# Transformer blocks with latent attention, routed experts and windowed local attention

A Trainium2 kernel in Tile, and a series of changes to it. Each change is traced through the code, then its result is given.

The kernel handles 4096 rows as 32 tiles of 128 rows, in 8 groups of four, through three sections with their own tile pools; the middle section runs its two layers as 16 groups and 64 tiles. Within a section each stage is a lane of weighted steps, and `in_turn` merges the lanes by sorting the midpoints of the steps, which fixes the code order. TensorE fills PSUM banks of tags `s`, `tp` and `acc`, ScalarE and VectorE empty them, GpSimd does elementwise work on SBUF, and DMAs on the sync queue load and store. Tile places all semaphores, while `tc.manual_schedule(engines=ordered)` keeps TensorE, VectorE, ScalarE and GpSimd in code order. In the middle section `project_tile` fills the four-tile buffer `x1` of a group, and `forward` shifts, normalizes, widens into `u` and narrows back into `G`.

## The inputs

The reference program's inputs, by name, type and shape:

~~~text
L0_attn_x: float32 [2, 2048, 256]
L0_attn_qkv_w: float32 [256, 768]
L0_attn_qkv_b: float32 [768]
L0_attn_rq_w: float32 [256, 64]
L0_attn_rq_b: float32 [64]
L0_attn_rkv_w: float32 [256, 128]
L0_attn_rkv_b: float32 [128]
L0_attn_rout_w: float32 [64, 256]
L0_attn_rout_b: float32 [256]
L0_attn_out_w: float32 [256, 256]
L0_attn_out_b: float32 [256]
L0_attn_gl_w: float32 [16, 1]
L0_attn_gr_w: float32 [16, 1]
L0_ffn_Wr: float32 [8, 256]
L0_ffn_W1: float32 [8, 256, 1024]
L0_ffn_b1: float32 [8, 1024]
L0_ffn_Wo: float32 [1024, 256]
L0_ffn_bo: float32 [256]
L0_ffn_gamma: float32 [256]
L0_ffn_beta: float32 [256]
L1_attn_ln1_g: float32 [256]
L1_attn_ln1_b: float32 [256]
L1_attn_w_qkv: float32 [256, 768]
L1_attn_b_qkv: float32 [768]
L1_attn_w_out: float32 [256, 256]
L1_attn_b_out: float32 [256]
L1_attn_ln2_g: float32 [256]
L1_attn_ln2_b: float32 [256]
L1_attn_w1: float32 [256, 1024]
L1_attn_b1: float32 [1024]
L1_attn_w2: float32 [1024, 256]
L1_attn_b2: float32 [256]
L1_ffn_wqkv: float32 [2, 256, 1536]
L1_ffn_q_scale: float32 [2, 64]
L1_ffn_k_scale: float32 [2, 64]
L1_ffn_wo: float32 [2, 512, 256]
L1_ffn_ln_g: float32 [2, 256]
L1_ffn_ln_b: float32 [2, 256]
L1_ffn_w1: float32 [2, 256, 1364]
L1_ffn_b1: float32 [2, 1364]
L1_ffn_w2: float32 [2, 682, 256]
L1_ffn_b2: float32 [2, 256]
~~~

## The kernel

This version passes the check below. Parts that the changes do not touch are left out, as marked.

~~~python
from contextlib import ExitStack
import concourse.bass as bass
import concourse.tile as tile
from concourse import mybir
from concourse._compat import with_exitstack
F32 = mybir.dt.float32
AF = mybir.ActivationFunctionType
ALU = mybir.AluOpType
AX = mybir.AxisListType
P = 128
B, S, D = 2, 2048, 256
NT = B * S // P
TPB = S // P
GT = 4
GW = GT * P
NG = NT // GT
GPB = NG // B
E, FF = 8, 1024
I32 = mybir.dt.int32
FT = NT + E - 1
DH, INNER, HID = 64, 512, 682
HC = 6
BIG = 1e30
CAP = 1e29
@with_exitstack
def kernel_body(ctx: ExitStack, tc: tile.TileContext, io: dict, col: dict):
    nc = tc.nc
    ordered = {e.engine for e in (nc.tensor, nc.vector, nc.scalar, nc.gpsimd)}
    PS = bass.MemoryType.PSUM
    def sb(pool, shape, tag, bufs=None):
        kw = {} if bufs is None else {"bufs": bufs}
        return pool.tile(list(shape), F32, name=tag, tag=tag, **kw)
    const = ctx.enter_context(tc.tile_pool(name="const", bufs=1, side="left"))
    ps = ctx.enter_context(tc.tile_pool(name="ps", bufs=2, space=PS))
    def bank(tag):
        return ps.tile([P, 512], F32, name=tag, tag=tag, bufs=4 if tag == "s" else 2)
# ... lines 37 to 44 left out
    def cc(name, i=0, p=P):
        return cols[0:p, col[name] + i : col[name] + i + 1]
    rmem = ctx.enter_context(tc.tile_pool(name="rmem", bufs=1, space=bass.MemoryType.DRAM))
    rows_r, rows_s = (
        rmem.tile([B * S, D], F32, name=n).rearrange("(n p) d -> p n d", p=P) for n in ("rows_r", "rows_s")
    )
    ysort = rmem.tile([FT * P, D], F32, name="ysort")
    ati = const.tile([P, NT], I32, name="ati", tag="ati")
# ... lines 53 to 57 left out
    def bc(ap, axis, shape):
        return ap.unsqueeze(axis).to_broadcast(list(shape))
# ... lines 60 to 68 left out
    def normalize(out, in_, mv, rs, i):
        nc.vector.tensor_scalar(out, in_, mv[:, i, 0:1], rs[:, i : i + 1], ALU.subtract, ALU.mult)
    def in_turn(*lanes):
        order = []
        for i, (a, b, lane) in enumerate(lanes):
            total, at = sum(w for w, _ in lane), 0.0
            for w, do in lane:
                order.append((a + (b - a) * (at + w / 2) / total, i, len(order), do))
                at += w
        for _, _, _, do in sorted(order, key=lambda x: x[:3]):
            do()
    def soften(pr, sc, mask, mn):
        nc.vector.tensor_tensor_reduce(pr, sc, mask, 1.0, CAP, ALU.add, ALU.min, mn)
    def weigh16(pool, q, kT, bi, nk, mask, strips, zs, blk):
        banks = [bank("s") for _ in strips]
        k0 = P + 64 * (bi - nk + 1)
# ... lines 85 to 137 left out
    def sums():
        return [bank("acc").rearrange("p (b q) -> p b q", q=P) for _ in range(2)]
# ... lines 140 to 159 left out
    def project_q(hT, w, q, bq, c):
# ... lines 161 to 166 left out
        nc.vector.tensor_scalar(q[:, c, :, 1, :], m3, cc("odd"), bo[:, c : c + 1], ALU.mult, ALU.add)
    def project_k(hT, w, kT, bk, c):
        mm = bank("s")
        for k in range(2):
# ... lines 171 to 224 left out
    with ExitStack() as l0_ctx, tc.manual_schedule(engines=ordered):
        def pool(name, bufs, side, ctx=l0_ctx):
            return ctx.enter_context(tc.tile_pool(name=name, bufs=bufs, side=side))
        dram = l0_ctx.enter_context(tc.tile_pool(name="dram", bufs=1, space=bass.MemoryType.DRAM))
# ... lines 229 to 231 left out
        exi = l0.tile([P, FT], I32, name="exi", tag="exi")
        xsort = dram.tile([FT * P, D], F32, name="xsort")
# ... lines 234 to 285 left out
            def turn(c):
                tp = bank("tp")
                for t in range(GT):
                    nc.tensor.transpose(tp[:, t * P : (t + 1) * P], xg[:, t, c * P : (c + 1) * P], ident)
                copy(c, xT[:, c, :], tp)
# ... lines 291 to 315 left out
            def two(shape, tag):
                return [sb(xp, shape, f"{tag}{i}") for i in range(2)]
# ... lines 318 to 378 left out
        def open_experts():
            x_ctx.close()
            pm.append(pool("pm", 1, "right"))
# ... lines 382 to 458 left out
        groups, values, zss, accs, scores, turns, outs = {}, {}, {}, {}, {}, {}, {}
        def head(g):
            d = groups[g] = {}
            gi = g % GPB
# ... lines 463 to 516 left out
            lane += [(1, lambda c=c: project_q(xT, wqkv, d["q"], (bqe, bqo), c)) for c in range(2)]
            lane += [(1, lambda c=c: project_k(xT, wqkv, d["kT"], "a_bk", c)) for c in range(2)]
            return lane + [(1, latent_queries), (1, latent_keys)]
        def project_values(n):
# ... lines 521 to 574 left out
        def split(i):
            n, j = divmod(i, 4)
            return n, j // 2, ((0, 1), (2, 3))[j % 2], min(3, 2 * (n % TPB) + j // 2 + 1)
        def score(i):
            n, blk, strips, nk = split(i)
            if i % 4 == 0:
                zss[n] = sb(pa, [P, 2, 2, 4], "zs", 3)
            d = groups[n // GT]
            scores[i] = weigh16(pa, d["q"], d["kT"], 2 * (n % GT) + blk, nk, mask_a[blk], strips, zss[n], blk)
        def turn(i):
            turns[i] = turned(pa, scores.pop(i))
# ... lines 586 to 589 left out
        def latent_out(n):
# ... lines 591 to 616 left out
            return take, spread
        def finish(n):
            d = outs[n]
            def take():
                acc = accs.pop(n)
                d["aT"] = sums_out(pa, acc)
                zs = zss[n]
                nc.vector.tensor_scalar(zs, zs, 1e-30, None, ALU.max)
                nc.vector.reciprocal(zs, zs)
            def divide():
                d["o"] = divided(pa, d["aT"], zss.pop(n))
            lo = lambda: d["o"].rearrange("p b v s d -> p (b v s) d")
            def weigh():
                d["g1"] = sb(pa, [P, 16, 16], "g1")
                nc.gpsimd.tensor_tensor(d["g1"], lo(), bc(gl, 1, [P, 16, 16]), ALU.mult)
                nc.gpsimd.tensor_tensor(d["g1"], d["g1"], d["g2"], ALU.add)
                nc.gpsimd.tensor_tensor(lo(), lo(), d["rem"], ALU.subtract)
            def gate():
                d["gate"] = sb(pa, [P, 16], "gate")
                nc.vector.tensor_reduce(d["gate"], d["g1"], AX.X, ALU.add)
                nc.scalar.activation(d["gate"], d["gate"], AF.Exp, scale=-1.0)
            def mix():
                nc.vector.tensor_scalar(d["gate"], d["gate"], 1.0, None, ALU.add)
                nc.vector.reciprocal(d["gate"], d["gate"])
                nc.vector.tensor_tensor(lo(), lo(), bc(d["gate"], 2, [P, 16, 16]), ALU.mult)
                nc.gpsimd.tensor_tensor(lo(), lo(), d["rem"], ALU.add)
            def back():
                d["oT"] = turned_out(pa, d["o"].rearrange("p b v s d -> p b (v s d)"))
            def out():
                s = sb(pa, [P, D], "s")
                nc.vector.tensor_tensor(s, times_out(d["oT"], outw), bout, ALU.add)
                nc.sync.dma_start(rows_s[:, n, :], s)
                del outs[n]
            return [take, divide, weigh, gate, mix, back, out]
        def attention(g):
            lane = []
            none = lambda: None
            for n in range(GT * g, GT * (g + 1)):
                take, divide, weigh, gate, mix, back, out = finish(n - 1) if n else [none] * 7
                take_latent, spread = latent_out(n)
                ahead = [none] * 4
                if n + 1 < NT:
                    ahead = [lambda f=f, n=n: f(n + 1) for f in (weigh_latent, scale_latent, turn_latent, project_values)]
                among = [
                    [[take], [divide, lambda n=n: total_latent(n)], [weigh]],
                    [[take_latent], [gate], []],
                    [[mix, spread], [ahead[0]], [back]],
                    [[ahead[3], ahead[1]], [out], [ahead[2]]],
                ]
                for j in range(4):
                    i = 4 * n + j
                    lane += [(1, lambda i=i: turn(i))] + [(0.3, f) for f in among[j][0]]
                    if i + 1 < 4 * NT:
                        lane.append((1, lambda i=i: score(i + 1)))
                    lane += [(0.3, f) for f in among[j][1]] + [(1, lambda i=i: total(i))]
                    lane += [(0.3, f) for f in among[j][2]]
            return lane
        in_turn((0, 1, prep(0)), (0.5, 1.5, prep(1)), (0.9, 1.8, head(0)))
        project_values(0)
        weigh_latent(0)
        score(0)
        scale_latent(0)
        turn_latent(0)
        flow = experts()
        shares = [0, 0, 0.36, 1, 1, 1, 1, 0.85]
        weight = sum(w for w, _ in flow) / sum(shares)
        sends = [(1, lambda t=t: send(t)) for t in range(NT)]
        for g in range(NG):
            lanes = [(0, 1, attention(g))]
            if g < NG - 1:
                lanes.append((0.05, 0.75, head(g + 1)))
            if g == 0:
                lanes += [(0.3 * k, 0.3 * k + 0.35, prep(2 + k)) for k in range(3)]
            if g == 1:
                lanes += [(0.16 * k, 0.16 * k + 0.25, prep(5 + k)) for k in range(3)]
                lanes += [(0.6, 0.68, route()), (0.7, 1, sends[0:11])]
            if g == 2:
                lanes.append((0, 0.56, sends[11:]))
                lanes.append((0.57, 0.62, [(1, open_experts)] + [(1, lambda i=i: expert_load(i)) for i in range(2)]))
            share, due = [], weight * shares[g]
            while flow and (due > 0 or g == NG - 1):
                due -= flow[0][0]
                share.append(flow.pop(0))
            if share:
                lanes.append((1 - shares[g] if g == 2 else 0, shares[g] if g == NG - 1 else 1, share))
            in_turn(*lanes)
        for step in finish(NT - 1):
            step()
    wd = ctx.enter_context(tc.tile_pool(name="wd", bufs=1, side="left"))
    gres = ctx.enter_context(tc.tile_pool(name="gres", bufs=1, side="right"))
    G = sb(gres, [P, NT, D], "G")
    with tc.tile_pool(name="pd", bufs=2, side="left") as pd, tc.manual_schedule(engines=ordered):
        NR, NM = 2 * NG, 2 * NT
        wqkv, wo, w1, w2 = {}, {}, {}, {}
        def load_wqkv(l):
            wqkv[l] = sb(wd, [P, 2, 3 * INNER], "d_wqkv")
            nc.sync.dma_start(wqkv[l], io["L1_ffn_wqkv"][l].rearrange("(k p) n -> p k n", p=P))
        def load_wo(l):
            wo[l] = sb(wd, [P, INNER // P, D], "d_wo")
            nc.sync.dma_start(wo[l], io["d_wo"][l].rearrange("(k p) n -> p k n", p=P))
        def load_w12(l):
            w1[l] = sb(wd, [P, 2, 2, HC * P], "d_w1")
            nc.sync.dma_start(
                w1[l].rearrange("p k a n -> p k (a n)"), io["d_w1"][l].rearrange("(k p) n -> p k n", p=P)
            )
            w2[l] = sb(wd, [P, HC, D], "d_w2")
            nc.sync.dma_start(w2[l], io["d_w2"][l].rearrange("(k p) n -> p k n", p=P))
        base = sb(pd, [P, TPB, 4, 32], "base", 1)
        rows = sb(pd, [P, 2, D + 128], "rows_d", 1)
        rw = sb(pd, [P, 2, 4, 2, 32], "rw", 1)
        def load_rest():
            load_wqkv(0)
            nc.sync.dma_start(base, io["rot"].rearrange("(n p) a d -> p n a d", p=P))
            nc.sync.dma_start(rows, io["rows_d"].unsqueeze(0).to_broadcast([P, 2, D + 128]))
            load_wo(0)
            load_w12(0)
            w = rows[:, :, D : D + 128].rearrange("p l (a h d) -> p l a h d", a=2, h=2)
            for l in range(2):
                nc.vector.tensor_copy(rw[:, l, 0:2, :, :], w[:, l])
                nc.vector.tensor_scalar(rw[:, l, 2:4, 0, :], w[:, l, :, 1, :], -1.0, None, ALU.mult)
                nc.vector.tensor_copy(rw[:, l, 2:4, 1, :], w[:, l, :, 0, :])
        def head64(u):
            return slice(64 * u, 64 * u + 64)
        def weigh64(qT, kT, blk, nk):
            banks = [bank("s") for _ in range(2)]
            k0 = P + 64 * (blk - nk + 1)
            for w in range(2):
                for e in range(2):
                    for u in range(2):
                        nc.tensor.matmul(
                            banks[u][64 * e : 64 * e + 64, 192 * w : 192 * w + 64 * nk],
                            lhsT=qT[head64(u), 2 * w + e, 64 * blk : 64 * blk + 64],
                            rhs=kT[head64(u), 2 * w + e, k0 : k0 + 64 * nk],
                            start=True,
                            stop=True,
                        )
            prs = []
            for sc in banks:
                pr = sb(pd, [P, nk, 2, 64], "pr", 4)
                mn = sb(pd, [P, 2], "mn", 6)
                for w in range(2):
                    soften(
                        pr[:, :, w, :],
# ... lines 760 to 780 left out
        shifted = {}
        heads, x1s, tiles, scores, turns, accs, outs = {}, {}, {}, {}, {}, {}, {}
        def group(r):
            return slice((r % NG) * GT, (r % NG) * GT + GT)
        def shifted_rows(what, r):
            if (what, r) not in shifted:
                xs = shifted[what, r] = sb(pd, [P, GT, P], what)
                if r % GPB == 0:
                    nc.gpsimd.memset(xs[0:1, 0, :], 0.0)
            return shifted[what, r]
        def shift(what, r, x, t0=0, nt=GT):
# ... lines 792 to 796 left out
            if t0 < c:
                nc.sync.dma_start(xs[0:1, t0 + 1 : c + 1, :], h[127:128, t0:c, :])
            if b == GT and r % GPB < GPB - 1:
                nc.sync.dma_start(shifted_rows(what, r + 1)[0:1, 0, :], h[127:128, GT - 1, :])
        def head(r):
            x = G[:, group(r), :]
            lane = []
            if r < NG:
                d = {}
                def fetch():
                    d["mv"] = sb(pd, [P, GT, 2], "h_mv", 2)
                    d["rs"] = sb(pd, [P, GT], "h_rs", 2)
                    nc.sync.dma_start(x, xin[:, group(r), :])
                    d["sg"] = sb(pd, [P, GT, D], "sg", 1)
                    nc.sync.dma_start(d["sg"], rows_s[:, group(r), :])
                    d["yg"] = sb(pd, [P, GT, D], "yg", 1)
                def gather(t):
                    n = r * GT + t
                    nc.gpsimd.indirect_dma_start(
                        d["yg"][:, t, :], None, ysort, bass.IndirectOffsetOnAxis(ap=ati[:, n : n + 1], axis=0)
                    )
                def residual(t):
                    nc.gpsimd.tensor_tensor(d["sg"][:, t, :], d["sg"][:, t, :], d["yg"][:, t, :], ALU.mult)
                    nc.vector.tensor_tensor(x[:, t, :], x[:, t, :], d["sg"][:, t, :], ALU.add)
                    ln_moments(pd, d["mv"], t, [x[:, t, :]])
                lane.append((0.1, fetch))
                lane += [(0.3, lambda t=t: gather(t)) for t in range(GT)]
                lane.append((3, lambda: None))
                lane.append((1, lambda: nc.scalar.activation(d["yg"], d["yg"], AF.Silu)))
                lane += [(1, lambda t=t: residual(t)) for t in range(GT)]
                lane.append((0.1, lambda: nc.sync.dma_start(rows_r[:, group(r), :], x)))
                lane.append((1, lambda: ln_rsqrt(d["rs"], d["mv"], 1e-5)))
                lane.append((2, lambda: None))
                for t in range(GT):
                    lane.append((1, lambda t=t: normalize(x[:, t, :], x[:, t, :], d["mv"], d["rs"], t)))
            lane.append((0.1, lambda: shift("xs_a", r, x)))
            def turn(c):
                if r not in heads:
                    heads[r] = sb(pd, [P, 2, GW], "hT")
                tp = bank("tp")
                for t in range(GT):
                    nc.tensor.transpose(
                        tp[:, t * P : (t + 1) * P], shifted["xs_a", r][:, t, :] if c else x[:, t, 0:P], ident
                    )
                copy(c, heads[r][:, c, :], tp)
            return lane + [(1, lambda: turn(0)), (2, lambda: None), (1, lambda: turn(1))]
        def turn_tile(m, j):
            if m < 0 or f"{j}T" in tiles[m]:
                return
            d = tiles[m]
            if j:
                dst = d["1T"] = sb(pd, [P, 4, 2 * P], "kT", 3)
                if m % TPB:
                    nc.gpsimd.tensor_copy(dst[:, :, 0:P], tiles[m - 1]["1T"][:, :, P:])
                dst = dst[:, :, P:]
            else:
                dst = d["0T"] = sb(pd, [P, 4, P], "qT", 3)
            tp = bank("tp")
            for c in range(4):
                nc.tensor.transpose(
                    tp[:, c * P : (c + 1) * P],
                    d["sq"][:, j, 2 * c : 2 * c + 2, :].rearrange("p h d -> p (h d)"),
                    ident,
                )
            copy(j, dst, tp.rearrange("p (c q) -> p c q", c=4))
        def prepare(m):
            l, r, t = m // NT, m // GT, m % GT
            d = tiles[m] = {}
            def begin():
                d["tab"] = tab = sb(pd, [P, 4, 2, 32], "tab")
                nc.gpsimd.tensor_tensor(tab, bc(base[:, m % TPB, :, :], 2, [P, 4, 2, 32]), rw[:, l], ALU.mult)
                d["qk"] = sb(pd, [P, 2, 8, DH], "scr", 5)
            def project(j):
                mm = bank("s")
                for k in range(2):
                    nc.tensor.matmul(
                        mm,
                        lhsT=heads[r][:, k, t * P : (t + 1) * P],
                        rhs=wqkv[l][:, k, j * INNER : (j + 1) * INNER],
# ... lines 876 to 897 left out
            def cross(hf):
                if not hf:
                    d["r2"] = sb(pd, [P, 2, 8, DH], "scr", 5)
                nc.gpsimd.tensor_tensor(
# ... lines 902 to 920 left out
            def join():
                nc.vector.tensor_tensor(d["sq"], d["sq"], d["r2"], ALU.add)
# ... lines 923 to 938 left out
            ]
        def score(i):
            n, blk = i // 2, i % 2
            scores[i] = weigh64(tiles[n]["0T"], tiles[n]["1T"], blk, min(3, i % (2 * TPB) + 1))
        def turn_weights(i):
            turns[i] = turned(pd, scores.pop(i))
        def sum_block(i):
            n, blk = i // 2, i % 2
            if not blk:
                accs[n] = [
                    bank("acc")[:, 0 : 4 * (DH + 1)].rearrange("p (b u d) -> p b u d", b=2, u=2) for _ in range(2)
                ]
            keys = [(m, b) for m in (n - 1, n) for b in range(2)][blk : blk + 3][3 - min(3, i % (2 * TPB) + 1) :]
            collect64(turns.pop(i), accs[n], blk, [tiles[m]["v"][:, b, :, :] for m, b in keys])
        def divide(n):
            acc = accs.pop(n)
            rz = sb(pd, [P, 2, 2, 2], "rz")
            for w in range(2):
                nc.vector.tensor_copy(rz[:, w, :, :], acc[w][:, :, :, DH])
            nc.vector.reciprocal(rz, rz)
            o = outs[n] = sb(pd, [P, 2, 2, 2, DH], "o")
            for w in range(2):
                nc.vector.tensor_tensor(
                    o[:, :, :, w, :], acc[w][:, :, :, 0:DH], bc(rz[:, w, :, :], 3, [P, 2, 2, DH]), ALU.mult
                )
        def turn_out(n):
            o = outs[n]
            tp = bank("tp")
            for u in range(2):
                for b in range(2):
                    i = 2 * u + b
                    nc.tensor.transpose(
                        tp[:, i * P : (i + 1) * P], o[:, b, u, :, :].rearrange("p w d -> p (w d)"), ident
                    )
            oT = outs[n] = sb(pd, [P, 2, 2, 2, 64], "oT")
            for u in range(2):
                copy(
                    u,
                    oT[:, u, :, :, :].rearrange("p e b q -> p b e q"),
                    tp[:, u * 256 : (u + 1) * 256].rearrange("p (b e q) -> p b e q", b=2, e=2),
                )
        def project_tile(n):
            r, t = n // GT, n % GT
            oT = outs.pop(n)
            mm = bank("s")
            for c in range(4):
                nc.tensor.matmul(
                    mm[:, 0:D],
                    lhsT=oT[:, c // 2, c % 2, :, :].rearrange("p b q -> p (b q)"),
                    rhs=wo[n // NT][:, c, :],
                    start=(c == 0),
                    stop=(c == 3),
                )
            if r not in x1s:
                x1s[r] = sb(pd, [P, GT, D], "x1")
            nc.vector.tensor_tensor(x1s[r][:, t, :], mm[:, 0:D], G[:, n % NT, :], ALU.add)
            if n == NT - 1:
                load_wo(1)
        def finish(n):
            return [(0.5, lambda: divide(n)), (0.5, lambda: turn_out(n)), (1, lambda: project_tile(n))]
        def attention(r):
            lane = []
            for i in range(2 * GT * r, 2 * GT * (r + 1)):
                done = finish(i // 2 - 1) if i % 2 == 0 and i else []
                lane.append((1, lambda i=i: turn_weights(i)))
                lane += done[0:1]
                if i + 1 < 2 * NM:
                    lane.append((1, lambda i=i: score(i + 1)))
                lane += done[1:2]
                lane.append((1, lambda i=i: sum_block(i)))
                lane += done[2:3]
            return lane
        def forward(r, t0=0, nt=GT):
            d = {}
            l, g = r // NG, r % NG
            ts, w = range(t0, t0 + nt), nt * P
            def begin():
                d["x1"] = x1s[r]
                shift("xs_b", r, d["x1"], t0, nt)
                d["mv"] = sb(pd, [P, GT, 2], "f_mv", 2)
                d["rs"] = sb(pd, [P, GT], "f_rs", 2)
                d["h2"] = sb(pd, [P, GT, P], "h2", 1)
                d["h2T"] = sb(pd, [P, 2, GW], "h2T", 1)
            def moments(t):
                ln_moments(pd, d["mv"], t, [d["x1"][:, t, 0:P], shifted["xs_b", r][:, t, :]])
            def norm(t):
                xs = shifted["xs_b", r]
                normalize(d["h2"][:, t, :], d["x1"][:, t, 0:P], d["mv"], d["rs"], t)
                normalize(xs[:, t, :], xs[:, t, :], d["mv"], d["rs"], t)
            def turn(c):
                tp = bank("tp")
                for i, t in enumerate(ts):
                    nc.tensor.transpose(
                        tp[:, i * P : (i + 1) * P], shifted["xs_b", r][:, t, :] if c else d["h2"][:, t, :], ident
                    )
                out = d["h2T"][:, c, 0:w]
                if c:
                    nc.scalar.activation(out, tp[:, 0:w], AF.Identity, bias=cc(f"d_lb{l}", c), scale=cc(f"d_lg{l}", c))
                else:
                    nc.vector.tensor_scalar(out, tp[:, 0:w], cc(f"d_lg{l}", c), cc(f"d_lb{l}", c), ALU.mult, ALU.add)
            def widen(cs):
                if "u" not in d:
                    d["u"] = sb(pd, [P, HC, GW], "u", 1)
                for c in cs:
                    ga = []
                    for a in (1, 0):
                        mm = bank("s")[:, 0:w]
                        for k in range(2):
                            nc.tensor.matmul(
                                mm,
                                lhsT=w1[l][:, k, a, c * P : (c + 1) * P],
                                rhs=d["h2T"][:, k, 0:w],
                                start=(k == 0),
                                stop=(k == 1),
                            )
                        ga.append(mm)
                    ge = sb(pd, [P, GW], "ge")[:, 0:w]
                    nc.scalar.activation(ge, ga[0], AF.Gelu, bias=cc(f"d_b1g{l}", c))
                    nc.vector.scalar_tensor_tensor(
                        d["u"][:, c, 0:w], ga[1], cc(f"d_b1a{l}", c), ge, ALU.add, ALU.mult
                    )
            def narrow(t):
                x1, i = d["x1"][:, t, :], t - t0
                nc.gpsimd.tensor_tensor(x1, x1, rows[:, l, 0:D], ALU.add)
                mm = bank("s")
                for c in range(HC):
                    nc.tensor.matmul(
                        mm[:, 0:D],
                        lhsT=d["u"][:, c, i * P : (i + 1) * P],
                        rhs=w2[l][:, c, :],
                        start=(c == 0),
                        stop=(c == HC - 1),
                    )
                nc.vector.tensor_tensor(G[:, g * GT + t, :], mm[:, 0:D], x1, ALU.add)
            lane = [(0.1, begin), (3, lambda: None)]
            lane += [(0.7, lambda t=t: moments(t)) for t in ts]
            lane += [(1, lambda: ln_rsqrt(d["rs"][:, t0 : t0 + nt], d["mv"][:, t0 : t0 + nt, :], 1e-5))]
            lane += [(0.5, lambda: None)]
            lane += [(0.7, lambda t=t: norm(t)) for t in ts]
            lane += [(0.7, lambda c=c: turn(c)) for c in range(2)] + [(0.5, lambda: None)]
            lane += [(5, lambda: widen(range(0, 3))), (5, lambda: widen(range(3, 6)))]
            lane += [(2.5, lambda t=t: narrow(t)) for t in ts]
            if l:
                gg = G[:, g * GT + t0 : g * GT + t0 + nt, :]
                lane.append((0.5, lambda: nc.scalar.activation(gg, gg, AF.Silu)))
            if r == NG - 1:
                lane.append((0, lambda: load_w12(1)))
            return lane
        begin, *rest = head(0)
        begin[1]()
        load_rest()
        in_turn((0, 1, rest))
        in_turn((0, 1, prepare(0)), (0.8, 1.8, prepare(1)))
        score(0)
        for r in range(NR):
            lanes = [(0, 1, attention(r))]
            ahead = [prepare(m) for m in range(GT * r + 2, min(GT * r + GT + 2, NM))]
            if r == NG - 1:
                ahead.insert(2, [(0, lambda: load_wqkv(1)), (8, lambda: None)])
            if r == NR - 1:
                ahead.append([(1, lambda j=j: turn_tile(NM - 1, j)) for j in range(2)])
            lanes.append((0, 1 if r < NR - 1 else 0.5, sum(ahead, [])))
            if r < NR - 1:
                lanes.append((0, 0.45, head(r + 1)))
            if r:
                lanes.append((0.17, 1 if r < NR - 1 else 0.66, forward(r - 1)))
            if r == NR - 1:
                lanes.append((0.7, 1, forward(r, 0, 2)))
            in_turn(*lanes)
        in_turn((0, 0.5, finish(NM - 1)), (0, 1, forward(NR - 1, 2, 1)))
        in_turn((0, 1, forward(NR - 1, 3, 1)))
    cw_qkv = sb(wd, [P, 2, 3 * D], "d_wqkv")
    nc.sync.dma_start(cw_qkv, io["L1_attn_w_qkv"].rearrange("(k p) n -> p k n", p=P))
    cw_out = sb(wd, [P, 2, D], "d_wo")
    nc.sync.dma_start(cw_out, io["c_out_w"].rearrange("(k p) n -> p k n", p=P))
    w1 = sb(wd, [P, 2, 4 * D], "d_w1")
    nc.sync.dma_start(w1, io["L1_attn_w1"].rearrange("(k p) n -> p k n", p=P))
    w2 = sb(wd, [P, 8, D], "d_w2")
    nc.sync.dma_start(w2, io["L1_attn_w2"].rearrange("(k p) n -> p k n", p=P))
    with tc.tile_pool(name="pc", bufs=2, side="left") as pc, tc.manual_schedule(engines=ordered):
        rows = load_rows(pc, "rows_c")
        bout, b2 = rows[:, 0:256], rows[:, 256:512]
        bv = load_halves(pc, "halves_c")
        bq = masked_biases(pc, "c_bq")
        zero_v = sb(pc, [P, 2, P], "zero_v", 1)
        nc.vector.memset(zero_v, 0.0)
        yout = io["out"].rearrange("b (n p) d -> p (b n) d", p=P)
        groups, values, zss, accs, scores, turns, outs = {}, {}, {}, {}, {}, {}, {}
        def head(g):
            d = groups[g] = {}
            gi = g % GPB
            def fetch():
                d["rg"] = sb(pc, [P, GT, D], "rg", 3)
                nc.sync.dma_start(d["rg"], rows_r[:, g * GT : (g + 1) * GT, :])
                d["mv"] = sb(pc, [P, GT, 2], "h_mv")
                d["rs"] = sb(pc, [P, GT], "h_rs")
                d["r2"] = sb(pc, [P, GT], "h_r2")
            def scales():
                v, rs, r2 = d["mv"][:, :, 1], d["rs"], d["r2"]
                ln_rsqrt(rs, d["mv"], 1e-5)
                nc.gpsimd.tensor_tensor(r2, rs, rs, ALU.mult)
                nc.gpsimd.tensor_tensor(r2, r2, v, ALU.mult)
                nc.gpsimd.tensor_scalar(r2, r2, 1e-5, 1.0, ALU.add, ALU.mult)
                nc.gpsimd.tensor_tensor(r2, r2, nhalf[:, 0:GT], ALU.pow)
                nc.gpsimd.tensor_tensor(r2, r2, rs, ALU.mult)
            def norm(t):
                if not t:
                    d["x"] = sb(pc, [P, GT, D], "xn")
                    d["h"] = sb(pc, [P, GT, D], "h", 1)
                normalize(d["x"][:, t, :], d["rg"][:, t, :], d["mv"], d["rs"], t)
                normalize(d["h"][:, t, :], d["rg"][:, t, :], d["mv"], d["r2"], t)
                nc.gpsimd.tensor_tensor(d["x"][:, t, :], d["x"][:, t, :], bout, ALU.add)
            def turn(c):
                if not c:
                    d["hT"] = sb(pc, [P, 2, GW], "hT")
                tp = bank("tp")
                for t in range(GT):
                    nc.tensor.transpose(tp[:, t * P : (t + 1) * P], d["h"][:, t, c * P : (c + 1) * P], ident)
                affine(d["hT"][:, c, :], tp, c, "c_ln1_g", "c_ln1_b")
            def keys(c):
                if not c:
                    d["kT"] = sb(pc, [P, 2, P + GW], "kT")
                    if gi:
                        nc.gpsimd.tensor_copy(d["kT"][:, :, 64:P], groups[g - 1]["kT"][:, :, GW + 64 :])
                    else:
                        nc.gpsimd.memset(d["kT"][:, :, 64:P], 0.0)
                project_k(d["hT"], cw_qkv, d["kT"], "c_bk", c)
            def queries(c):
                if not c:
                    d["q"] = sb(pc, [P, 2, 2 * GT, 2, 64], "q")
                project_q(d["hT"], cw_qkv, d["q"], bq, c)
            lane = [(0.1, fetch), (3, lambda: None)]
            lane += [(0.7, lambda t=t: ln_moments(pc, d["mv"], t, [d["rg"][:, t, :]])) for t in range(GT)]
            lane += [(1, scales), (3, lambda: None)]
            lane += [(1, lambda t=t: norm(t)) for t in range(GT)] + [(0.5, lambda: None)]
            lane += [(1, lambda c=c: turn(c)) for c in range(2)] + [(0.5, lambda: None)]
            lane += [(2, lambda c=c: keys(c)) for c in range(2)]
            return lane + [(2, lambda c=c: queries(c)) for c in range(2)]
        def affine(out, tp, c, scale, shift):
            if c:
                nc.scalar.activation(out, tp, AF.Identity, bias=cc(shift, c), scale=cc(scale, c))
            else:
                nc.vector.tensor_scalar(out, tp, cc(scale, c), cc(shift, c), ALU.mult, ALU.add)
        def project_values(n):
            values[n] = project_v(pc, groups[n // GT]["hT"], cw_qkv, bv, n % GT)
        def score(i):
            n, strips = i // 2, ((0, 1), (2, 3))[i % 2]
            if i % 2 == 0:
                zss[n] = sb(pc, [P, 2, 2, 4], "zs", 3)
            g, zs = groups[n // GT], zss[n]
            banks = [bank("s").rearrange("p (b v n) -> p b v n", b=2, v=2) for _ in strips]
            for blk in range(2):
                bi = 2 * (n % GT) + blk
                for v in range(2):
                    for sc, st in zip(banks, strips):
                        h = slice(32 * st, 32 * st + 32)
                        nc.tensor.matmul(
                            sc[:, blk, v, :],
                            lhsT=g["q"][h, v, bi, :, :].rearrange("p e q -> p (e q)"),
                            rhs=g["kT"][h, v, 64 + 64 * bi : 192 + 64 * bi],
                            start=True,
                            stop=True,
                        )
            scores[i] = []
            for sc, st in zip(banks, strips):
                pr = sb(pc, [P, 4, 2, 64], "pr", 4)
                mn = sb(pc, [P, 2, 2], "mn", 6)
                parts = [(blk, v, pr[:, 2 * blk : 2 * blk + 2, v, :]) for blk in range(2) for v in range(2)]
                for blk, v, w in parts:
                    soften(
                        w,
                        sc[:, blk, v, :].rearrange("p (k j) -> p k j", j=64),
                        mask_c.rearrange("p (k j) -> p k j", j=64),
                        mn[:, blk, v : v + 1],
                    )
                for blk, v, w in parts:
                    nc.scalar.activation(
                        w, w, AF.Exp, bias=mn[:, blk, v : v + 1], scale=-1.0, accum_out=zs[:, v, blk, st : st + 1]
                    )
                scores[i].append(pr)
        def total(i):
# ... lines 1220 to 1222 left out
            acc, pts = accs[n], turns.pop(i)
            before_v = values[n - 1] if n % TPB else zero_v
            vs = [(before_v, 1), (values[n], 0), (values[n], 1)]
            for blk in range(2):
                for k in range(2):
                    vt, h = vs[blk + k]
                    for v in range(2):
                        for pt, st in zip(pts, strips):
# ... lines 1231 to 1236 left out
                            )
        def finish(n):
            d = {}
            g, t = n // GT, n % GT
            def take():
                nc.vector.reciprocal(zss[n], zss[n])
                d["aT"] = sums_out(pc, accs.pop(n))
            def divide():
                d["o"] = divided(pc, d["aT"], zss.pop(n))
            def back():
                d["oT"] = turned_out(pc, d["o"].rearrange("p b v s d -> p b (v s d)"))
            def out():
                if not t:
                    groups[g]["y"] = sb(pc, [P, GT, D], "y")
                nc.vector.tensor_tensor(
                    groups[g]["y"][:, t, :], times_out(d["oT"], cw_out), groups[g]["x"][:, t, :], ALU.add
                )
            return [take, divide, back, out]
        def attention(g):
            lane = []
            none = lambda: None
            for n in range(GT * g, GT * (g + 1)):
                take, divide, back, out = finish(n - 1) if n else [none] * 4
                ahead = (lambda n=n: project_values(n + 1)) if n + 1 < NT else none
                for i, among in ((2 * n, (take, divide, back)), (2 * n + 1, (out, ahead, none))):
                    def turn(i=i):
                        turns[i] = turned(pc, scores.pop(i))
                    lane += [(2, turn), (0.3, among[0])]
                    if i + 1 < 2 * NT:
                        lane.append((2, lambda i=i: score(i + 1)))
                    lane += [(0.3, among[1]), (2, lambda i=i: total(i)), (0.3, among[2])]
            return lane
        def forward(g, t0=0, nt=GT):
            d = {}
            ts = range(t0, t0 + nt)
            w = nt * P
            def moments(t):
                if t == t0:
                    d["mv"] = sb(pc, [P, GT, 2], "f_mv")
                    d["rs"] = sb(pc, [P, GT], "f_rs")
                ln_moments(pc, d["mv"], t, [groups[g]["y"][:, t, :]])
            def norm(t):
                if t == t0:
                    d["h2"] = sb(pc, [P, GT, D], "h2", 1)
                y = groups[g]["y"][:, t, :]
                normalize(d["h2"][:, t, :], y, d["mv"], d["rs"], t)
                nc.gpsimd.tensor_tensor(y, y, b2, ALU.add)
            def turn(c):
                if not c:
                    d["h2T"] = sb(pc, [P, 2, GW], "h2T", 1)
                tp = bank("tp")
                for i, t in enumerate(ts):
                    nc.tensor.transpose(tp[:, i * P : (i + 1) * P], d["h2"][:, t, c * P : (c + 1) * P], ident)
                affine(d["h2T"][:, c, 0:w], tp[:, 0:w], c, "c_ln2_g", "c_ln2_b")
            def widen(cs):
                if not cs[0]:
                    d["m"] = sb(pc, [P, 8, GW], "m1", 1)
                for c in cs:
                    mm = bank("s")[:, 0:w]
                    for k in range(2):
                        nc.tensor.matmul(
                            mm,
                            lhsT=w1[:, k, c * P : (c + 1) * P],
                            rhs=d["h2T"][:, k, 0:w],
                            start=(k == 0),
                            stop=(k == 1),
                        )
                    nc.scalar.activation(d["m"][:, c, 0:w], mm, AF.Gelu, bias=cc("c_b1", c))
            def narrow(t):
                mm = bank("s")[:, 0:D]
                i = t - t0
                for c in range(8):
                    nc.tensor.matmul(
                        mm, lhsT=d["m"][:, c, i * P : (i + 1) * P], rhs=w2[:, c, :], start=(c == 0), stop=(c == 7)
                    )
                out = groups[g]["y"][:, t, :]
                nc.vector.tensor_tensor(out, mm, out, ALU.add)
                nc.gpsimd.tensor_tensor(out, out, G[:, g * GT + t, :], ALU.mult)
                nc.gpsimd.tensor_tensor(out, out, groups[g]["rg"][:, t, :], ALU.add)
                nc.sync.dma_start(yout[:, g * GT + t, :], out)
            lane = [(0.7, lambda t=t: moments(t)) for t in ts]
            lane += [(0.5, lambda: ln_rsqrt(d["rs"][:, t0 : t0 + nt], d["mv"][:, t0 : t0 + nt, :], 1e-5))]
            lane += [(1, lambda: None)]
            lane += [(0.7, lambda t=t: norm(t)) for t in ts] + [(0.3, lambda: None)]
            lane += [(0.7, lambda c=c: turn(c)) for c in range(2)] + [(0.7, lambda: None)]
            lane += [(3.4, lambda c=c: widen((c, c + 1))) for c in range(0, 8, 2)]
            return lane + [(3.4, lambda t=t: narrow(t)) for t in ts]
        in_turn((0, 1, head(0)))
        project_values(0)
        score(0)
        for g in range(NG):
            lanes = [(0, 1, attention(g))]
            if g < NG - 1:
                lanes.append((0.17, 0.9, head(g + 1)))
            if g:
                lanes.append((0.2, 1 if g < NG - 1 else 0.68, forward(g - 1)))
# ... lines 1333 to 1362 left out
_DIRECT = [
# ... lines 1364 to 1407 left out
    def row(*vs):
        return np.concatenate([np.asarray(v).reshape(-1) for v in vs])[None, :]
    def even_odd(m):
        return m.reshape(2, 4, 2, 16, -1).transpose(2, 0, 1, 3, 4).reshape(2, P, -1)
# ... lines 1412 to 1434 left out
def kernel(**inputs):
# ... lines 1436 to 1440 left out
    io = {
        n: nc.dram_tensor(f"in_{n}_dram", v.shape, mybir.dt.from_np(v.dtype), kind="ExternalInput").ap()
        for n, v in arrays.items()
    }
    io["out"] = nc.dram_tensor("out_dram", (B, S, D), F32, kind="ExternalOutput").ap()
# ... lines 1446 to 1450 left out
~~~

## The check

Each version is built for the chip and then run in the instruction-level simulator with its race detector on. The run must end, and the outputs must be finite and agree with the reference within bounds. A version can fail by a data race (a PSUM bank conflict among them), a semaphore race, a deadlock, NaN or inf, wrong values, a read of memory that it has not written, or a refusal by the build. The simulator fills memory that was never written with NaN and refuses most reads of bytes that still belong to an earlier tile. Tile gives a tile its slot at its first write; tiles of one tag take their slots in the order in which the code first writes them, while other ready work may be reordered; a deadlock over slots is found when the kernel is built.

## Change 1, to the kernel above

~~~diff
--- before.py
+++ after.py
@@ -999,14 +999,18 @@
         def attention(r):
             lane = []
             for i in range(2 * GT * r, 2 * GT * (r + 1)):
-                done = finish(i // 2 - 1) if i % 2 == 0 and i else []
-                lane.append((1, lambda i=i: turn_weights(i)))
-                lane += done[0:1]
-                if i + 1 < 2 * NM:
-                    lane.append((1, lambda i=i: score(i + 1)))
-                lane += done[1:2]
-                lane.append((1, lambda i=i: sum_block(i)))
-                lane += done[2:3]
+                n, odd = i // 2 - 1, i % 2
+                def small(i=i, n=n, odd=odd):
+                    if n >= 0 and not odd:
+                        divide(n)
+                    if i + 1 < 2 * NM:
+                        score(i + 1)
+                    sum_block(i)
+                lane += [(1, lambda i=i: turn_weights(i)), (1, lambda: None), (1.5, small)]
+                if n >= 0:
+                    lane.append((1, lambda n=n: project_tile(n)) if odd else (0.5, lambda n=n: None))
+                    if not odd:
+                        lane.append((0.5, lambda n=n: turn_out(n)))
             return lane
         def forward(r, t0=0, nt=GT):
             d = {}
@@ -1101,9 +1105,9 @@
             if r < NR - 1:
                 lanes.append((0, 0.45, head(r + 1)))
             if r:
-                lanes.append((0.17, 1 if r < NR - 1 else 0.66, forward(r - 1)))
+                lanes.append((0.25, 1 if r < NR - 1 else 0.74, forward(r - 1)))
             if r == NR - 1:
-                lanes.append((0.7, 1, forward(r, 0, 2)))
+                lanes.append((0.76, 1, forward(r, 0, 2)))
             in_turn(*lanes)
         in_turn((0, 0.5, finish(NM - 1)), (0, 1, forward(NR - 1, 2, 1)))
         in_turn((0, 1, forward(NR - 1, 3, 1)))
~~~

The change regroups `attention` so that `divide`, `score` and `sum_block` run as one step, delays `turn_out` and `project_tile`, and starts the `forward` lanes later. Two things are to be checked: whether `divide(n)` reads both `acc` banks before `sum_block` takes them for the next tile, and whether `project_tile` has written every `x1` tile that `begin` passes to `shift`.

For an even `i` from 2 on, `small` runs `divide(n)` with `n = i // 2 - 1`, then `score(i + 1)`, then `sum_block(i)`. `divide(n)` pops `accs[n]` and issues its VectorE reads of `acc[0]` and `acc[1]`. Only afterwards does `sum_block(i)` ask for two new `bank("acc")` tiles, and the tag has two buffers. The sums that `divide(n)` needs were issued by `sum_block(i - 2)` and `sum_block(i - 1)`, so it waits for nothing later, and both banks come free for the next tile.

From group 1 on, `attention` weighs 8 × 4.5 = 36. Three tiles of group r − 1 are projected inside that group, and `project_tile` of the fourth stands at 8.5/36 = 0.236 of group r. The lane of `forward(r - 1)` starts at 0.25, behind it. In group 15 tiles 60 and 61 are projected at 0.486 and 0.736, before the lane of `forward(r, 0, 2)` at 0.76. Tile 62 comes at 0.986, before the next `in_turn`, and tile 63 in `finish(NM - 1)`, before the last one. Each `begin` finds its `x1` tiles written.

Verdict: it passes the check.

Result: the version passed the check.

## Change 2, on top of change 1

~~~diff
--- before.py
+++ after.py
@@ -1105,9 +1105,9 @@
             if r < NR - 1:
                 lanes.append((0, 0.45, head(r + 1)))
             if r:
-                lanes.append((0.25, 1 if r < NR - 1 else 0.74, forward(r - 1)))
+                lanes.append((0.17, 1 if r < NR - 1 else 0.66, forward(r - 1)))
             if r == NR - 1:
-                lanes.append((0.76, 1, forward(r, 0, 2)))
+                lanes.append((0.7, 1, forward(r, 0, 2)))
             in_turn(*lanes)
         in_turn((0, 0.5, finish(NM - 1)), (0, 1, forward(NR - 1, 2, 1)))
         in_turn((0, 1, forward(NR - 1, 3, 1)))
~~~

The change moves the start of the `forward(r - 1)` lane to 0.17 and that of `forward(r, 0, 2)` to 0.7, keeping the regrouped `attention`. Two things are to be checked: whether `project_tile` of the last tile in group `r - 1` is issued before `begin` hands `x1` to `shift`, and whether both tiles read by `forward(r, 0, 2)` are projected before its `begin`.

In every group r from 1 on, `attention` weighs 36, and `project_tile` of tile 4r − 1, the last tile of group r − 1, stands at 8.5/36 = 0.236. The lane of `forward(r - 1)` starts at 0.17, and `begin` is its first step; in group 1 it has weight 0.1 of 32.1 and falls at 0.17 + 0.83 × 0.05/32.1 = 0.171.

So in group 1 `begin` hands `x1s[0]` to `shift` with `nt` of 4 while only indices 0 to 2 have been written. The printed copy of `h[127:128, GT - 1, :]` takes row 127 of index 3, and `moments` needs `xs_b` for all four `t`. The read precedes its writer in code order, so Tile can only hold the write behind the read. The bytes of `x1` at index 3 are leftovers of earlier pools, which the simulator refuses and a chip would use as data.

In group 15 `forward(r, 0, 2)` begins just past 0.7. Tile 60 is projected at 0.486, but tile 61 only at 0.736. That is a second fault of the same kind; group 1 meets the first one fourteen groups earlier.

Verdict: it reads memory that it has not written, or goes out of bounds.

Result: the version read memory that it had not written, or went out of bounds.

~~~text
RuntimeError: Attempt to read data for sbuf tensor x1_12500 (id: 1795) accessed memory that's potentially conflicting with
  - w1_10780 (line 32, id: 1547)
~~~

## Change 3, on top of change 1

~~~diff
--- before.py
+++ after.py
@@ -1007,10 +1007,10 @@
                         score(i + 1)
                     sum_block(i)
                 lane += [(1, lambda i=i: turn_weights(i)), (1, lambda: None), (1.5, small)]
-                if n >= 0:
-                    lane.append((1, lambda n=n: project_tile(n)) if odd else (0.5, lambda n=n: None))
-                    if not odd:
-                        lane.append((0.5, lambda n=n: turn_out(n)))
+                if odd:
+                    lane.append((1, lambda n=n: project_tile(n) if n >= 0 else None))
+                else:
+                    lane += [(0.5, lambda: None), (0.5, lambda n=n: turn_out(n) if n >= 0 else None)]
             return lane
         def forward(r, t0=0, nt=GT):
             d = {}
@@ -1105,9 +1105,9 @@
             if r < NR - 1:
                 lanes.append((0, 0.45, head(r + 1)))
             if r:
-                lanes.append((0.25, 1 if r < NR - 1 else 0.74, forward(r - 1)))
+                lanes.append((0.17, 1 if r < NR - 1 else 0.66, forward(r - 1)))
             if r == NR - 1:
-                lanes.append((0.76, 1, forward(r, 0, 2)))
+                lanes.append((0.7, 1, forward(r, 0, 2)))
             in_turn(*lanes)
         in_turn((0, 0.5, finish(NM - 1)), (0, 1, forward(NR - 1, 2, 1)))
         in_turn((0, 1, forward(NR - 1, 3, 1)))
~~~

The change gives the first tile's steps in `attention` the same weights as later ones, using empty placeholders, and starts the `forward` lanes at 0.17 and 0.7. Two things are to be checked: whether each `score` in the first group still follows the `turn_tile` calls it depends on, and whether `begin` in `forward` calls `shift` only after `project_tile` has written the `x1` tiles read.

In group 0 the two blocks with `n` of −1 now weigh 4.5 each in place of 3.5, so the total goes from 34 to 36. The `score` calls that need a new tile sit in the blocks of `i` = 1, 3, 5 and 7; they move from 0.184, 0.419, 0.684 and 0.949 to 0.201, 0.451, 0.701 and 0.951. The `prepare` lanes keep their places, so these calls only move later against `turn_tile`. `score(1)` uses tile 0, which `score(0)` read before the loop. This place keeps the order of the version it starts from.

In group 1 `begin` of `forward(0)` stands at 0.17 + 0.83 × 0.05/32.1 = 0.171, and `project_tile(3)` at 8.5/36 = 0.236. `shift` is therefore issued on all four tiles of `x1s[0]` when index 3 has no writer before it. It reads bytes of `x1` left by earlier pools; a chip would shift stale rows.

The start at 0.7 repeats the fault in group 15, where tile 61 is projected at 0.736. Group 1 is reached first.

Verdict: it reads memory that it has not written, or goes out of bounds.

Result: the version read memory that it had not written, or went out of bounds.

~~~text
RuntimeError: Attempt to read data for sbuf tensor x1_12502 (id: 1795) accessed memory that's potentially conflicting with
  - w1_10780 (line 32, id: 1547)
~~~

## Change 4, to the kernel above

~~~diff
--- before.py
+++ after.py
@@ -1090,21 +1090,22 @@
         in_turn((0, 1, rest))
         in_turn((0, 1, prepare(0)), (0.8, 1.8, prepare(1)))
         score(0)
+        lanes = []
         for r in range(NR):
-            lanes = [(0, 1, attention(r))]
+            lanes.append((r, r + 1, attention(r)))
             ahead = [prepare(m) for m in range(GT * r + 2, min(GT * r + GT + 2, NM))]
             if r == NG - 1:
                 ahead.insert(2, [(0, lambda: load_wqkv(1)), (8, lambda: None)])
             if r == NR - 1:
                 ahead.append([(1, lambda j=j: turn_tile(NM - 1, j)) for j in range(2)])
-            lanes.append((0, 1 if r < NR - 1 else 0.5, sum(ahead, [])))
+            lanes.append((r, r + (1 if r < NR - 1 else 0.5), sum(ahead, [])))
             if r < NR - 1:
-                lanes.append((0, 0.45, head(r + 1)))
-            if r:
-                lanes.append((0.17, 1 if r < NR - 1 else 0.66, forward(r - 1)))
-            if r == NR - 1:
-                lanes.append((0.7, 1, forward(r, 0, 2)))
-            in_turn(*lanes)
+                lanes.append((r, r + 0.45, head(r + 1)))
+            if r < NR - 3:
+                lanes.append((r + 1.25, r + 2.65, forward(r)))
+        lanes += [(NR - 1.75, NR - 0.56, forward(NR - 3)), (NR - 0.75, NR - 0.24, forward(NR - 2))]
+        lanes.append((NR - 0.24, NR, forward(NR - 1, 0, 2)))
+        in_turn(*lanes)
         in_turn((0, 0.5, finish(NM - 1)), (0, 1, forward(NR - 1, 2, 1)))
         in_turn((0, 1, forward(NR - 1, 3, 1)))
     cw_qkv = sb(wd, [P, 2, 3 * D], "d_wqkv")
~~~

The change collects the lanes of all groups into one `in_turn` call and lets the `forward` lanes up to `forward(NR - 3)` run across group boundaries, each overlapping the next. Two things are to be checked: whether `load_w12(1)` is issued after the last use of layer 0's weights and before layer 1's first, and whether the two `x1` slots are released before `project_tile` starts another group.

`load_w12(1)` is the last step of `forward(7)`, with weight 0, so it falls at the lane's end, 7 + 2.65 = 9.65. The last `narrow` of layer 0 is at 9.595, and the first `widen` of layer 1, in `forward(8)`, at 9.877. Layer 0's weights are read before the load is issued and layer 1's after it.

For `x1`, `attention(2)` weighs 32, and `project_tile(8)`, which opens `x1s[2]`, stands at 12.5/32, position 2.391. `forward(0)` now spans 1.25 to 2.65 with weight 32.1; its `narrow` steps fall at 2.268, 2.377, 2.486 and 2.595. Two of them follow `project_tile(8)`.

At 2.391 `x1s[0]` and `x1s[1]` hold the two slots that pool `pd` gives the tag. The VectorE add of `project_tile(8)` waits for `x1s[0]` to be released. The release needs the VectorE adds of `narrow(2)` and `narrow(3)`, which stand behind that add on an engine kept in code order. VectorE waits for work queued behind its own waiting instruction, and nothing frees a slot.

Verdict: it deadlocks.

Result: the version deadlocked.

~~~text
DeadlockException: Deadlock detected!
Tile d_wqkv_18958 (needed by I-18959, InstDMACopy from kernel.py::713) is waiting for a slot of tag 'd_wqkv' (without tag= or offset=, a tile's tag is its name) of pool 'wd' (bufs=1); all of that tag's slots are held by d_wqkv_11931.
Tile d_wo_19589 (needed by I-19590, InstDMACopy from kernel.py::716) is waiting for a slot of tag 'd_wo' (without tag= or offset=, a tile's tag is its name) of pool 'wd' (bufs=1); all of that tag's slots are held by d_wo_11935.
Tile d_w1_20952 (needed by I-20953, InstDMACopy from kernel.py::719) is waiting for a slot of tag 'd_w1' (without tag= or offset=, a tile's tag is its name) of pool 'wd' (bufs=1); all of that tag's slots are held by d_w1_11937.
[cut]
~~~
